# A change to a kernel

A Trainium2 kernel in Tile for eight cores. Each change is traced through the code before it is run; then its result is given, and at the end why.

## The inputs

From the reference program:

~~~python
kernel_name = 'mk_xattn_seq_d1_seqx_r8_4beb77'
~~~

The reference program's inputs, by name, type and shape, before any split over the cores:

~~~text
x: bfloat16 [16, 64, 128]
ctx_1024: bfloat16 [16, 64, 128]
L0_xattn_sa_wq: bfloat16 [128, 128]
L0_xattn_sa_bq: bfloat16 [128]
L0_xattn_sa_wk: bfloat16 [128, 128]
L0_xattn_sa_bk: bfloat16 [128]
L0_xattn_sa_wv: bfloat16 [128, 128]
L0_xattn_sa_bv: bfloat16 [128]
L0_xattn_sa_wo: bfloat16 [128, 128]
L0_xattn_sa_bo: bfloat16 [128]
L0_xattn_ca_wq: bfloat16 [128, 128]
L0_xattn_ca_bq: bfloat16 [128]
L0_xattn_ca_wk: bfloat16 [128, 128]
L0_xattn_ca_bk: bfloat16 [128]
L0_xattn_ca_wv: bfloat16 [128, 128]
L0_xattn_ca_bv: bfloat16 [128]
L0_xattn_ca_wo: bfloat16 [128, 128]
L0_xattn_ca_bo: bfloat16 [128]
L0_xattn_ln1_g: bfloat16 [128]
L0_xattn_ln1_b: bfloat16 [128]
L0_xattn_ln2_g: bfloat16 [128]
L0_xattn_ln2_b: bfloat16 [128]
L0_xattn_ln3_g: bfloat16 [128]
L0_xattn_ln3_b: bfloat16 [128]
L0_xattn_router_w: bfloat16 [128, 8]
L0_xattn_router_b: bfloat16 [8]
L0_xattn_e_w1: bfloat16 [8, 128, 512]
L0_xattn_e_b1: bfloat16 [8, 512]
L0_xattn_e_w2: bfloat16 [8, 512, 128]
L0_xattn_e_b2: bfloat16 [8, 128]
~~~

## The kernel

This version passes the check below.

~~~python
import contextlib
from concourse import bass, mybir
from concourse.libnrt import TRN2_NUM_CORES_PER_NODE as NODE
from concourse.libnrt import PhysicalAddress, get_dma_mask_from_physical, logical_to_physical_core_id
BF = mybir.dt.bfloat16
F32 = mybir.dt.float32
U32 = mybir.dt.uint32
ALU = mybir.AluOpType
ACTF = mybir.ActivationFunctionType
AX = mybir.AxisListType
ET = mybir.EngineType
CORES = ("core_a", "core_b", "hbm")
NEG = -1.0e30
SCALE = float(8.0**-0.5)
EPS = 1e-5
EPS_HI = 167 * 2.0**-24
def input_shard_spec():
    return {"x": (CORES, None, None), "ctx_1024": (CORES, None, None)}
def kernel(tc, ins, outs):
    nc = tc.nc
    out = outs[0]
    P = {k.removeprefix("L0_xattn_"): v for k, v in ins.items()}
    mm = nc.tensor.matmul
    V, A = nc.vector, nc.scalar
    with contextlib.ExitStack() as st:
        sb = st.enter_context(tc.sbuf_pool(name="sb", bufs=1))
        ps = st.enter_context(tc.psum_pool(name="ps", bufs=1))
        def T(shape, dt, name):
            return sb.tile(shape, dt, name=name, tag=name)
        B = [ps.tile([128, 512], F32, name=f"bank{i}", tag=f"bank{i}") for i in range(8)]
        st.enter_context(tc.manual_schedule(engines={ET.PE, ET.DVE, ET.Activation, ET.SP, ET.Pool}))
        A.preload_act_table_set("natural_log_exp_and_others")
        x_sb = T([128, 128], BF, "x_sb")
        ctx_sb = T([128, 128], BF, "ctx_sb")
        W = {n: T([128, 128], BF, "w_" + n) for n in
             ["sa_wq", "sa_wk", "sa_wv", "sa_wo", "ca_wq", "ca_wk", "ca_wv", "ca_wo"]}
        ROWS = {"sa_bq": ("vq", 0), "sa_bv": ("vv", 0), "sa_bo": ("vc", 0), "ln1_g": ("vc", 1), "ln1_b": ("vc", 2),
                "ca_bo": ("vd", 2), "ca_bq": ("vc", 4), "ca_bv": ("vw", 0), "ln2_g": ("vd", 0), "ln2_b": ("vd", 1),
                "ln3_g": ("ve", 0), "ln3_b": ("ve", 1)}
        VT = {n: T([128, 128], BF, n) for n in ("vq", "vv", "vc", "vw", "vd", "ve")}
        rb = T([128, 8], BF, "rb")
        b2 = T([128, 128], BF, "b2")
        GROUPS = [range(1, 6), range(6, 8)]
        every = [T([32, len(g), 512], BF, f"every{i}") for i, g in enumerate(GROUPS)]
        b1 = T([128, 512], BF, "b1")
        w1 = T([128, 8, 512], BF, "w1")
        w2 = T([128, 8, 4, 128], BF, "w2")
        rw = T([128, 8], BF, "rw")
        junk = T([128, 128], BF, "junk")
        ident = T([128, 128], BF, "ident")
        maskS = T([128, 64], BF, "maskS")
        iota8 = T([128, 8], F32, "iota8")
        nc.gpsimd.memset(ident[:], 1.0)
        V.memset(maskS[:], 0.0)
        nc.gpsimd.affine_select(out=ident[:], in_=ident[:], pattern=[[1, 128]], compare_op=ALU.is_equal, fill=0.0,
                                base=0, channel_multiplier=-1)
        for r in (slice(0, 64), slice(64, 128)):
            nc.gpsimd.affine_select(out=maskS[r, :], in_=maskS[r, :], pattern=[[-1, 64]], compare_op=ALU.is_ge,
                                    fill=NEG, base=0, channel_multiplier=1)
        V.memset(junk[:], 0.0)
        for n in ("vv", "vq", "vc", "vw"):
            V.memset(VT[n][:], 0.0)
        bs = T([128, 9], F32, "bs")
        V.memset(bs[:, 6:8], 0.0)
        V.memset(bs[:, 8:9], 128 * EPS)
        ones = T([128, 128], BF, "ones")
        epsr = T([128, 128], BF, "epsr")
        inner = T([128, 4], F32, "inner")
        innerb = T([128, 4], BF, "innerb")
        V.tensor_reduce(out=inner[:], in_=ident[:].rearrange("p (g i e) -> p i g e", g=4, i=4), axis=AX.XY, op=ALU.add)
        V.tensor_copy(out=innerb[:], in_=inner[:])
        half16 = T([128, 16], BF, "half16")
        onesRS = T([128, 64], BF, "onesRS")
        V.memset(half16[:], 0.0)
        V.memset(onesRS[:], 0.0)
        for h2 in range(2):
            V.memset(half16[64 * h2 : 64 * h2 + 64, 8 * h2 : 8 * h2 + 8], 1.0)
            for i2 in range(2):
                c0 = 32 * i2 + 16 * i2 + 8 * h2
                V.memset(onesRS[64 * h2 : 64 * h2 + 64, c0 : c0 + 8], 1.0)
        V.memset(ones[:], 1.0)
        V.memset(epsr[:], 0.0)
        V.memset(epsr[0:1, :], EPS_HI)
        V.memset(epsr[32:33, :], EPS - EPS_HI)
        mean = T([128, 128], BF, "mean")
        V.memset(mean[:], 1.0 / 128)
        nident = T([128, 128], BF, "nident")
        V.tensor_scalar(out=nident[:], in0=ident[:], scalar1=-1.0, scalar2=None, op0=ALU.mult)
        center = T([128, 128], BF, "center")
        V.tensor_tensor(out=center[:], in0=ident[:], in1=mean[:], op=ALU.subtract)
        v4s = T([128, 8, 2, 32], BF, "sa_v4")
        v4c = T([128, 8, 2, 32], BF, "ca_v4")
        combT = T([128, 128], BF, "combT")
        combb = T([128, 128], BF, "combb")
        def row_to_cols(o, name, n, start, stop):
            t, i = ROWS[name]
            mm(o, lhsT=VT[t][:], rhs=ident[:, i : i + 1].broadcast_to([128, n]), start=start, stop=stop,
               skip_group_check=True)
        def row_to_rows(o, name, start, stop):
            t, i = ROWS[name]
            mm(o, lhsT=ident[:, i : i + 1].broadcast_to([128, 128]), rhs=VT[t][:], start=start, stop=stop,
               skip_group_check=True)
        def load_w(name, eng=nc.sync):
            eng.dma_start(out=W[name][:], in_=P[name][:, :])
        def load_v(name, eng=nc.gpsimd):
            t, i = ROWS[name]
            eng.dma_start(out=VT[t][i : i + 1, :], in_=P[name].rearrange("(o d) -> o d", o=1))
        nc.sync.dma_start(out=x_sb[:], in_=P["x"].rearrange("b s d -> (b s) d"))
        load_w("sa_wk")
        load_w("sa_wq")
        load_v("sa_bq", nc.sync)
        nc.sync.dma_start(out=ctx_sb[:], in_=P["ctx_1024"].rearrange("b s d -> (b s) d"))
        load_w("sa_wv")
        load_w("ca_wk")
        load_w("sa_wo")
        load_w("ca_wq")
        load_w("ca_wv")
        load_w("ca_wo")
        nc.sync.dma_start(out=w1[:], in_=P["e_w1"].rearrange("e d f -> d e f"))
        for n in ("sa_bv", "sa_bo", "ln1_g", "ln1_b"):
            load_v(n)
        def warm(bank, n, w=4, c0=0, start=True):
            for _ in range(n):
                mm(bank[:, c0 : c0 + w * 128], lhsT=junk[:], rhs=junk[:, None, :].broadcast_to([128, w, 128]),
                   start=start, stop=True, skip_group_check=True)
        def warm_half(bank, n):
            for _ in range(n):
                mm(bank[0:64, 0:128], lhsT=junk[:, 0:64], rhs=junk[:], start=True, stop=True, skip_group_check=True)
        half = [slice(0, 64), slice(64, 128)]
        def T2(dt, name):
            return [T([128, 64], dt, f"{name}{i}") for i in range(2)]
        def reciprocals(R, pfx):
            lr, rr = T2(F32, pfx + "lr"), T2(F32, pfx + "rr")
            for i in range(2):
                A.activation(lr[i][:], R[:, half[i]], ACTF.Ln)
            for i in range(2):
                A.activation(rr[i][:], lr[i][:], ACTF.Exp, scale=-1.0)
            return rr
        def halves(ap):
            return ap.rearrange("d (b k) -> d b k", b=2)
        def dup(src, d):
            nc.gpsimd.tensor_copy(out=d[:], in_=halves(src)[:, :, None, :].broadcast_to([128, 2, 2, 64]))
        def kbd_v(t, kbd, i, n):
            V.tensor_tensor(out=kbd[:, :, i:n, :],
                            in0=halves(t[:, 0:128])[:, :, None, :].broadcast_to([128, 2, n - i, 64]),
                            in1=innerb[:, None, i:n, None].broadcast_to([128, 2, n - i, 64]), op=ALU.mult)
        def kbd_a(t, kbd, i):
            A.activation(kbd[:, :, i, :], halves(t[:, 0:128]), ACTF.Copy, scale=inner[:, i : i + 1])
        def v_mm(t, dup, w, b, bbs=range(2)):
            for bb in bbs:
                o = t[:, bb * 128 : bb * 128 + 128]
                mm(o, lhsT=dup[:, bb, :, :].rearrange("d t k -> d (t k)"), rhs=W[w][:], start=(bb == 0), stop=False,
                   skip_group_check=True)
                row_to_rows(o, b, False, bb == 1)
        def v_evac(t, v4):
            src = t[:, 0:256].rearrange("p (bg i c) -> p bg i c", bg=8, i=2)
            for i2 in range(2):
                V.tensor_tensor(out=v4[:, :, i2, i2 * 16 : i2 * 16 + 16], in0=src[:, :, i2, :],
                                in1=half16[:, None, :].broadcast_to([128, 8, 16]), op=ALU.mult)
        def causal(BG, ST):
            for c0 in (0, 256):
                for g in range(4):
                    r = slice(64 * (g % 2), 64 * (g % 2) + 64)
                    for hf in range(2):
                        a, b = (ident[r, r], maskS[r, :]) if c0 == 0 else (maskS[r, :], ident[r, r])
                        t = (ST if c0 else BG)[g]
                        mm(t[64 * hf : 64 * hf + 64, c0 : c0 + 256], lhsT=a,
                           rhs=b[:, None, :].broadcast_to([64, 4, 64]), start=(c0 == 0 or g == 0), stop=False,
                           tile_position=(64 * (g % 2), 64 * hf), skip_group_check=True)
        def scores(BG, qT, kbd, first=()):
            for bb in range(2):
                for g in range(4):
                    r = slice(32 * g, 32 * g + 32)
                    mm(BG[g][64 * bb : 64 * bb + 64, 0:256], lhsT=qT[r, 64 * bb : 64 * bb + 64],
                       rhs=kbd[r, bb, :, :].rearrange("d i k -> d (i k)"), start=(g in first), stop=True,
                       tile_position=(32 * g, 64 * bb), skip_group_check=True)
        def scores_t(ST, qT, kbd, first=()):
            for i2 in range(2):
                for bb in range(2):
                    for g in range(4):
                        r = slice(32 * g, 32 * g + 32)
                        c0 = 256 + 128 * i2 + 64 * bb
                        mm(ST[g][:, c0 : c0 + 64], lhsT=kbd[r, bb, 2 * i2 : 2 * i2 + 2, :].rearrange("d i k -> d (i k)"),
                           rhs=qT[r, 64 * bb : 64 * bb + 64], start=(g in first and i2 + bb == 0), stop=False,
                           tile_position=(32 * g, 0), skip_group_check=True)
        def softmax_max(BG, m, g):
            V.tensor_reduce(out=m[:, 4 * g : 4 * g + 4], in_=BG[g][:, 0:256].rearrange("p (i k) -> p i k", i=4),
                            axis=AX.X, op=ALU.max)
        def softmax_exp(ST, m, pT, g):
            for i2 in range(2):
                for h2 in range(2):
                    h = 4 * g + 2 * i2 + h2
                    c0 = 256 + 128 * i2
                    mm(ST[g][64 * h2 : 64 * h2 + 64, c0 : c0 + 128], lhsT=m[:, h : h + 1].broadcast_to([128, 64]),
                       rhs=nident[:], start=False, stop=True, skip_group_check=True)
            A.activation(pT[:, g, :, :].rearrange("p i n -> p (i n)"), ST[g][:, 256:512], ACTF.Exp, scale=SCALE)
        def pv_r(R, pT, g):
            q = slice(32 * g, 32 * g + 32)
            for i2 in range(2):
                mm(R[q, 0:128], lhsT=onesRS[:, i2 * 32 : i2 * 32 + 32], rhs=pT[:, g, i2, :],
                   start=(i2 == 0), stop=(i2 == 1), tile_position=(0, 32 * g))
        def pv_o(O, pT, v4, g):
            q = slice(32 * g, 32 * g + 32)
            for bb in range(2):
                for i2 in range(2):
                    mm(O[q, bb * 64 : bb * 64 + 64], lhsT=v4[:, bb * 4 + g, i2, :],
                       rhs=pT[:, g, i2, bb * 64 : bb * 64 + 64], start=(i2 == 0 and bb == 0),
                       stop=(i2 == 1 and bb == 1), tile_position=(0, 32 * g), skip_group_check=True)
        def out_mean(w, pfx):
            s = T([128, 1], F32, pfx + "s")
            u = T([128, 128], BF, pfx + "u")
            A.activation(u[:], w[:], ACTF.Copy, scale=-1.0 / 128, accum_out=s[:])
            return s
        def center_w(w, s, pfx):
            c = T([128, 128], BF, pfx + "c")
            A.activation(c[:], w[:], ACTF.Identity, bias=s[:])
            return c
        BG = B[0:4]
        ST = [B[5], *B[1:4]]
        warm(B[4], 1)
        causal(BG, ST)
        warm(B[4], 1, 2)
        xT = T([128, 128], BF, "xT")
        xTd = T([128, 2, 2, 64], BF, "xTd")
        mm(B[4][:, 0:128], lhsT=x_sb[:], rhs=ident[:], start=True, stop=True)
        V.tensor_copy(out=xT[:], in_=B[4][:, 0:128])
        warm(B[7], 1)
        dup(xT[:], xTd)
        for n in ("ca_bq", "ca_bv"):
            load_v(n)
        nc.gpsimd.memset(b1[:], 0.0)
        nc.gpsimd.dma_start(out=b1[0:8, :], in_=P["e_b1"][:, :])
        nc.gpsimd.dma_start(out=rw[:], in_=P["router_w"][:, :])
        for kp in (B[5], B[6]):
            mm(kp[:, 0:128], lhsT=W["sa_wk"][:], rhs=xT[:], start=(kp is B[6]), stop=True, skip_group_check=True)
        mm(B[7][:, 0:128], lhsT=W["sa_wq"][:], rhs=xT[:], start=True, stop=False, skip_group_check=True)
        row_to_cols(B[7][:, 0:128], "sa_bq", 128, False, True)
        warm(B[4], 1)
        kbd = T([128, 2, 4, 64], BF, "sa_kbd")
        kbd_v(B[5], kbd, 0, 3)
        kbd_a(B[6], kbd, 3)
        qT = T([128, 128], BF, "sa_qT")
        A.copy(out=qT[:], in_=B[7][:, 0:128])
        V.memset(v4s[:], 0.0)
        for t in (VT["vd"], VT["ve"], rb):
            V.memset(t[:], 0.0)
        scores(BG, qT, kbd)
        m = T([128, 16], BF, "sa_m")
        pT = T([128, 4, 2, 128], BF, "sa_pT")
        softmax_max(BG, m, 0)
        scores_t(ST, qT, kbd)
        for g in range(1, 4):
            softmax_max(BG, m, g)
        swo_mean = out_mean(W["sa_wo"], "swo")
        v_mm(B[4], xTd, "sa_wv", "sa_bv")
        softmax_exp(ST, m, pT, 0)
        softmax_exp(ST, m, pT, 1)
        mm(B[6][:, 0:128], lhsT=ctx_sb[:], rhs=ident[:], start=True, stop=True)
        cT = T([128, 128], BF, "cT")
        cTd = T([128, 2, 2, 64], BF, "cTd")
        V.tensor_copy(out=cT[:], in_=B[6][:, 0:128])
        softmax_exp(ST, m, pT, 2)
        v_evac(B[4], v4s)
        softmax_exp(ST, m, pT, 3)
        swoc = center_w(W["sa_wo"], swo_mean, "swo")
        dup(cT[:], cTd)
        for n in ("ln2_g", "ln2_b", "ca_bo", "ln3_g", "ln3_b"):
            load_v(n)
        nc.gpsimd.dma_start(out=rb[0:1, :], in_=P["router_b"].rearrange("(o d) -> o d", o=1))
        nc.gpsimd.memset(w2[0:1, 0, 0, 0:1], 0.0)
        nc.sync.dma_start(out=w2[:], in_=P["e_w2"].rearrange("e (p c) d -> p e c d", c=4))
        nc.gpsimd.memset(b2[:], 0.0)
        nc.gpsimd.dma_start(out=b2[0:8, :], in_=P["e_b2"][:, :])
        nc.gpsimd.memset(combb[:], 0.0)
        for t in every:
            nc.gpsimd.memset(t[:], 0.0)
        nc.gpsimd.iota(iota8[:], pattern=[[1, 8]], base=0, channel_multiplier=0, allow_small_or_imprecise_dtypes=True)
        mm(B[6][:, 128:256], lhsT=W["ca_wk"][:], rhs=cT[:], start=True, stop=True)
        mm(B[0][:, 0:8], lhsT=VT["vc"][:], rhs=ident[:, 0:8], start=True, stop=False, skip_group_check=True)
        for g in range(3):
            pv_r(B[5], pT, g)
        pv_o(B[7], pT, v4s, 0)
        pv_o(B[7], pT, v4s, 1)
        pv_r(B[5], pT, 3)
        pv_o(B[7], pT, v4s, 2)
        pv_o(B[7], pT, v4s, 3)
        cols = T([128, 8], F32, "cols")
        V.tensor_copy(out=cols[:], in_=B[0][:, 0:8])
        SBO, G1, B1 = (cols[:, i : i + 1] for i in range(3))
        ckbd = T([128, 2, 4, 64], BF, "ca_kbd")
        kbd_v(B[6][:, 128:256], ckbd, 0, 2)
        colb = T([128, 1], BF, "colb")
        V.tensor_copy(out=colb[:], in_=B1)
        rT = T([128, 128], BF, "rT")
        V.tensor_scalar(out=rT[:], in0=xT[:], scalar1=SBO, scalar2=None, op0=ALU.add)
        kbd_v(B[6][:, 128:256], ckbd, 2, 4)
        y = [B[4][:, 0:64], B[0][:, 256:320]]
        mm(B[2][:, 0:1], lhsT=W["ca_wq"][:], rhs=colb[:], start=True, stop=True, skip_group_check=True)
        for i in range(2):
            mm(y[i], lhsT=center[:], rhs=rT[:, half[i]], start=True, stop=False, skip_group_check=True)
        bqc = T([128, 1], BF, "bqc")
        V.tensor_tensor(out=bqc[:], in0=B[2][:, 0:1], in1=cols[:, 4:5], op=ALU.add)
        warm(B[1], 1)
        CST = [B[6], *B[1:4]]
        scores_t(CST, bqc[:].broadcast_to([128, 128]), ckbd, range(4))
        rr = reciprocals(B[5], "sa_")
        oT = T2(BF, "sa_oT")
        for i in range(2):
            V.tensor_tensor(out=oT[i][:], in0=B[7][:, half[i]], in1=rr[i][:], op=ALU.mult)
        wqg = T([128, 128], BF, "wqg")
        V.tensor_scalar(out=wqg[:], in0=W["ca_wq"][:], scalar1=G1, scalar2=None, op0=ALU.mult)
        sq, lg, rs = T2(BF, "n1sq"), T2(F32, "n1lg"), T2(F32, "n1rs")
        vr = [B[5][:, 0:64], B[7][:, 256:320]]
        ycb = T([128, 128], BF, "ycb")
        for i in range(2):
            mm(y[i], lhsT=swoc[:], rhs=oT[i][:], start=False, stop=True, skip_group_check=True)
            A.activation(sq[i][:], y[i], ACTF.Square)
            V.tensor_copy(out=ycb[:, half[i]], in_=y[i])
        for i in range(2):
            mm(vr[i], lhsT=ones[:], rhs=epsr[:, half[i]], start=True, stop=False, skip_group_check=True)
        warm(B[5], 2, 1, 128, False)
        for i in range(2):
            mm(vr[i], lhsT=mean[:], rhs=sq[i][:], start=False, stop=True, skip_group_check=True)
        for i in range(2):
            A.activation(lg[i][:], vr[i], ACTF.Ln)
        for i in range(2):
            A.activation(rs[i][:], lg[i][:], ACTF.Exp, scale=-0.5)
        V.memset(v4c[:], 0.0)
        qp = B[4][:, 128:256]
        mm(qp, lhsT=wqg[:], rhs=ycb[:], start=True, stop=True)
        v_mm(B[5], cTd, "ca_wv", "ca_bv")
        scores(BG, bqc[:].broadcast_to([128, 128]), ckbd, (0,))
        cqT = T([128, 128], BF, "ca_qT")
        for i in range(2):
            V.tensor_tensor(out=cqT[:, half[i]], in0=qp[:, half[i]], in1=rs[i][:], op=ALU.mult)
        v_evac(B[5], v4c)
        scores(BG, cqT, ckbd)
        m = T([128, 16], BF, "ca_m")
        pT = T([128, 4, 2, 128], BF, "ca_pT")
        softmax_max(BG, m, 0)
        scores_t(CST, cqT, ckbd)
        mm(B[7][:, 256:260], lhsT=VT["vd"][:], rhs=ident[:, 0:4], start=True, stop=True, skip_group_check=True)
        warm(B[5], 1, 3)
        warm(B[5], 1, 2)
        for g in range(1, 4):
            softmax_max(BG, m, g)
        cwoc = center_w(W["ca_wo"], out_mean(W["ca_wo"], "cwo"), "cwo")
        for g in range(4):
            softmax_exp(CST, m, pT, g)
            if g < 3:
                warm_half(B[5], 2)
        cols2 = T([128, 4], F32, "cols2")
        V.tensor_copy(out=cols2[:], in_=B[7][:, 256:260])
        G2, B2, CBO = (cols2[:, i : i + 1] for i in range(3))
        colb2 = T([128, 1], BF, "colb2")
        V.tensor_copy(out=colb2[:], in_=B2)
        xg = T([128, 128], F32, "xg")
        for i in range(2):
            V.scalar_tensor_tensor(out=xg[:, half[i]], in0=y[i], scalar=G1, in1=rs[i][:], op0=ALU.mult, op1=ALU.mult)
        rT = T([128, 128], BF, "crT")
        V.tensor_scalar(out=rT[:], in0=xg[:], scalar1=CBO, scalar2=B1, op0=ALU.add, op1=ALU.add)
        O, R = B[6], B[5]
        for g in range(4):
            pv_r(R, pT, g)
            pv_o(O, pT, v4c, g)
        H = [B[0], B[1], B[2], B[3], B[5], B[6], B[0], B[3]]
        def h_bias(e, chunks=range(4)):
            for c in chunks:
                mm(H[e][:, c * 128 : c * 128 + 128], lhsT=b1[:, c:512:4], rhs=ident[:, e : e + 1].broadcast_to([128, 128]),
                   start=(c == 0), stop=False, skip_group_check=True)
                if e == 0:
                    mm(H[e][:, c * 128 : c * 128 + 128], lhsT=w1[:, e, c:512:4], rhs=colb2[:].broadcast_to([128, 128]),
                       start=False, stop=False, skip_group_check=True)
        ahead = [(e, c) for e in range(6) for c in range(4)]
        def fill(n):
            for _ in range(min(n, len(ahead))):
                e, c = ahead.pop(0)
                h_bias(e, (c,))
        lnb = T([128, 256], F32, "lnb")
        y2 = [B[7][:, 0:64], B[4][:, 0:64]]
        vr = [B[5][:, 0:64], B[6][:, 0:64]]
        lg, rs2 = T2(F32, "n2lg"), T2(F32, "n2rs")
        oT, sq = (T2(BF, n) for n in ("n2oT", "n2sq"))
        for i in range(2):
            mm(y2[i], lhsT=center[:], rhs=rT[:, half[i]], start=True, stop=False, skip_group_check=True)
        for i, n in enumerate(("ln3_g", "ln3_b")):
            row_to_rows(B[7][:, 256 + i * 128 : 384 + i * 128], n, False, True)
        fill(5)
        rr = reciprocals(R, "ca_")
        for i in range(2):
            V.tensor_tensor(out=oT[i][:], in0=O[:, half[i]], in1=rr[i][:], op=ALU.mult)
        for i in range(2):
            mm(y2[i], lhsT=cwoc[:], rhs=oT[i][:], start=False, stop=True, skip_group_check=True)
            A.activation(sq[i][:], y2[i], ACTF.Square)
            mm(vr[i], lhsT=ones[:], rhs=epsr[:, half[i]], start=True, stop=False)
            if i == 0:
                fill(1)
        V.tensor_copy(out=lnb[:], in_=B[7][:, 256:512])
        fill(3)
        mm(vr[0], lhsT=mean[:], rhs=sq[0][:], start=False, stop=True)
        fill(2)
        mm(vr[1], lhsT=mean[:], rhs=sq[1][:], start=False, stop=True)
        for i in range(2):
            A.activation(lg[i][:], vr[i], ACTF.Ln)
        for i in range(2):
            A.activation(rs2[i][:], lg[i][:], ACTF.Exp, scale=-0.5)
        A.preload_act_table(ACTF.Gelu)
        rt = B[4][:, 256:264]
        mm(rt, lhsT=colb2[:].broadcast_to([128, 128]), rhs=rw[:], start=True, stop=False, skip_group_check=True)
        mm(rt, lhsT=ident[:, 0:1].broadcast_to([128, 128]), rhs=rb[:], start=False, stop=False, skip_group_check=True)
        fill(24)
        x2T = T([128, 128], BF, "x2T")
        for i in range(2):
            V.scalar_tensor_tensor(out=x2T[:].rearrange("d (t q) -> d q t", t=4)[:, 16 * i : 16 * i + 16, :],
                                   in0=y2[i].rearrange("d (q t) -> d q t", t=4), scalar=G2,
                                   in1=rs2[i][:].rearrange("d (q t) -> d q t", t=4), op0=ALU.mult, op1=ALU.mult)
        mm(rt, lhsT=x2T[:], rhs=rw[:], start=False, stop=True, skip_group_check=True)
        x2Tb = T([128, 128], BF, "x2Tb")
        V.tensor_scalar(out=x2Tb[:], in0=x2T[:], scalar1=B2, scalar2=None, op0=ALU.add)
        hT = T([128, 8, 4, 128], BF, "hT")
        def h_mm(e):
            for c in range(4):
                mm(H[e][:, c * 128 : c * 128 + 128], lhsT=w1[:, e, c:512:4], rhs=(x2T if e < 1 else x2Tb)[:], start=False, stop=(c == 3),
                   skip_group_check=True)
        def gelu(e, cs=range(4)):
            c0, c1 = cs[0], cs[-1] + 1
            A.activation(hT[:, e, c0:c1, :].rearrange("p c t -> p (c t)"), H[e][:, 128 * c0 : 128 * c1], ACTF.Gelu)
        E = [B[4], B[1], B[2], B[1], B[4], B[5], B[6], B[0]]
        def eo_mm(e):
            for c in range(4):
                mm(E[e][:, 0:128], lhsT=hT[:, e, c, :], rhs=w2[:, e, c, :], start=(c == 0), stop=(c == 3))
        mx = T([128, 8], F32, "mx")
        ix = T([128, 8], U32, "ix")
        ixf = T([128, 8], F32, "ixf")
        df = T([128, 8], F32, "df")
        th = T([128, 8], F32, "th")
        rec = T([128, 8], F32, "rec")
        sm = T([128, 4], F32, "sm")
        th2 = T([128, 1], F32, "th2")
        oh = T([128, 2, 8], F32, "oh")
        mp = T([128, 2, 8], F32, "mp")
        comb = T([128, 8], F32, "comb")
        acc = [T([128, 128], F32, f"acc{i}") for i in range(3)]
        def accumulate(e, a, b):
            src, c = E[e][:, 0:128], comb[:, e : e + 1]
            if b is None:
                V.tensor_scalar(out=a[:], in0=src, scalar1=c, scalar2=None, op0=ALU.mult)
            else:
                V.scalar_tensor_tensor(out=a[:], in0=src, scalar=c, in1=b[:], op0=ALU.mult, op1=ALU.add)
        def onehot(j):
            V.tensor_scalar(out=oh[:, j, :], in0=iota8[:], scalar1=ixf[:, j : j + 1], scalar2=0.5, op0=ALU.is_equal,
                            op1=ALU.mult)
        V.max(out=mx[:], in_=rt)
        V.tensor_scalar(out=df[:], in0=mx[:], scalar1=-1.0, scalar2=mx[:, 0:1], op0=ALU.mult, op1=ALU.add)
        V.max_index(out=ix[:], in_max=mx[:], in_values=rt)
        V.tensor_copy(out=ixf[:], in_=ix[:])
        A.activation(th[:], df[:], ACTF.Tanh, scale=0.5)
        h_mm(0)
        h_mm(1)
        h_mm(2)
        h_mm(3)
        h_mm(4)
        x2p = B[7][:, 0:128]
        mm(x2p, lhsT=x2Tb[:], rhs=ident[:], start=True, stop=False, skip_group_check=True)
        gelu(0)
        gelu(1)
        gelu(2)
        V.tensor_scalar(out=rec[:], in0=th[:], scalar1=1.0, scalar2=None, op0=ALU.add)
        onehot(0)
        V.reciprocal(out=rec[:], in_=rec[:])
        onehot(1)
        V.tensor_reduce(out=sm[:, 0:1], in_=rec[:], axis=AX.X, op=ALU.add)
        V.tensor_scalar(out=sm[:, 1:2], in0=rec[:, 1:2], scalar1=-1.0, scalar2=1.0, op0=ALU.mult, op1=ALU.add)
        V.tensor_tensor(out=mp[:, 0, :], in0=oh[:, 0, :], in1=oh[:, 1, :], op=ALU.add)
        V.tensor_scalar(out=sm[:, 2:3], in0=sm[:, 0:1], scalar1=2.0, scalar2=-8.0, op0=ALU.mult, op1=ALU.add)
        V.tensor_tensor(out=mp[:, 1, :], in0=oh[:, 0, :], in1=oh[:, 1, :], op=ALU.subtract)
        V.reciprocal(out=sm[:, 3:4], in_=sm[:, 2:3])
        V.tensor_tensor(out=sm[:, 0:1], in0=sm[:, 1:2], in1=sm[:, 3:4], op=ALU.mult)
        A.activation(th2[:], sm[:, 0:1], ACTF.Tanh)
        V.scalar_tensor_tensor(out=comb[:], in0=mp[:, 1, :], scalar=th2[:], in1=mp[:, 0, :], op0=ALU.mult, op1=ALU.add)
        nc.gpsimd.tensor_copy(out=combb[:, 0:8], in_=comb[:])
        h_mm(5)
        h_bias(6)
        h_mm(6)
        for e in range(3):
            eo_mm(e)
        for e in range(3, 6):
            gelu(e)
        accumulate(0, acc[0], None)
        mm(B[7][:, 128:256], lhsT=combb[:], rhs=ident[:], start=False, stop=True, skip_group_check=True)
        h_bias(7)
        h_mm(7)
        accumulate(1, acc[1], None)
        V.tensor_copy(out=combT[:], in_=B[7][:, 128:256])
        accumulate(2, acc[0], acc[0])
        mm(x2p, lhsT=combT[:], rhs=b2[:], start=False, stop=True, skip_group_check=True)
        V.tensor_tensor(out=acc[1][:], in0=x2p, in1=acc[1][:], op=ALU.add)
        gelu(6)
        gelu(7, range(2))
        gelu(7, range(2, 4))
        A.preload_act_table_set("natural_log_exp_and_others")
        for e in range(3, 8):
            eo_mm(e)
            accumulate(e, acc[1 - e % 2], acc[1 - e % 2])
        V.tensor_tensor(out=acc[2][:], in0=acc[0][:], in1=acc[1][:], op=ALU.add)
        a = acc[2]
        ba = T([128, 2], F32, "ba")
        V.bn_stats(out=bs[:, 0:6], in_=a[:])
        V.bn_aggr(out=ba[:], in_=bs[:])
        l3 = T([128, 1], F32, "l3")
        r3 = T([128, 1], F32, "r3")
        A.activation(l3[:], ba[:, 1:2], ACTF.Ln)
        A.activation(r3[:], l3[:], ACTF.Exp, scale=-0.5)
        yg = T([128, 128], F32, "yg")
        V.scalar_tensor_tensor(out=yg[:], in0=a[:], scalar=ba[:, 0:1], in1=lnb[:, 0:128], op0=ALU.subtract,
                               op1=ALU.mult)
        mine = T([128, 128], BF, "mine")
        V.scalar_tensor_tensor(out=mine[:], in0=yg[:], scalar=r3[:], in1=lnb[:, 128:256], op0=ALU.mult, op1=ALU.add)
        with tc.collective(replica_groups=[list(range(8))], shared_outs=[t[:] for t in every], sems=2) as cc:
            for arm in tc.SwitchCoreId([ET.Pool], n=4 * NODE):
                rank = arm.logical % 8
                first = (arm.logical - rank) % NODE
                phys = [logical_to_physical_core_id(first + r, arm.node_id_4 & 1, trn_type="TRN2") for r in range(8)]
                assert phys[rank] == arm.pa.phys
                to = PhysicalAddress.from_phys(phys[0])
                legal = [get_dma_mask_from_physical(p, phys[0]) for p in phys]
                if rank == 0:
                    cc.wait_entry_barrier(synchronizes=[t[:] for t in every])
                    for t, g, recv in zip(every, GROUPS, cc.sems):
                        cc.wait_inc(recv, sum(legal[r].bit_count() for r in g), acquire=[t[:]])
                    continue
                t, g, recv = next(i for i in zip(every, GROUPS, cc.sems) if rank in i[1])
                engines = [i for i in range(16) if legal[rank] >> i & 1]
                cc.remote_dma_fused([
                    bass.RemoteDMATransfer(
                        dma_engine_mask=sum(1 << i for i in engines[j::4]),
                        srcs=[mine[32 * j : 32 * j + 32, :]],
                        dsts=[bass.Dst(t[:, rank - g[0], 128 * j : 128 * j + 128], rid=to.rid, pnc=to.pnc,
                                       write_sem=recv.sem)],
                    ) for j in range(4)
                ])
        rows = out[:, :, :].rearrange("b s d -> (b s) d")
        nc.sync.dma_start(out=rows[0:128, :].rearrange("(q t) d -> t q d", t=4), in_=mine[:])
        for t, g in zip(every, GROUPS):
            nc.sync.dma_start(out=rows[128 * g[0] : 128 * g[-1] + 128, :].rearrange("(r p t) d -> p r (t d)", r=len(g), t=4),
                              in_=t[:])
~~~

## The check

Each version is built for the chip and then run in the instruction-level simulator with its race detector on. The run must end, and the outputs must be finite and agree with the reference within bounds. A version can fail by a data race, a semaphore race, a deadlock, NaN or inf, wrong values, a read of memory that it has not written, or a refusal by the build. The simulator fills memory that was never written with NaN and refuses most reads of bytes that still belong to an earlier tile. Tile gives a tile its slot at its first write; tiles of one tag take their slots in the order in which the code first writes them, while other ready work may be reordered; a deadlock over slots is found when the kernel is built. The race detector takes semaphore waits and drains, with what follows from them, as order. Queue order serves between TensorE's matmuls and transposes, except in the row-tile case below; on another engine it does not order a compute instruction's write after an earlier compute instruction's read, whatever the distance. It also counts as data races, when nothing orders them, two engines on one PSUM bank and 32-partition quadrant, reads included; two matmuls from different row tiles of one tiling mode into one bank and quadrant; and two Pool instructions in which different Q7 cores both read or both write the same 16 partitions, the cores being counted from each operand's start partition. A wait on an engine's compute instruction covers its earlier compute instructions. Most reads of SBUF or PSUM bytes last written under another tensor's name are refused, padding included.

## Change 1, to the kernel above

~~~diff
--- before.py
+++ after.py
@@ -183,9 +183,14 @@
                         mm(ST[g][:, c0 : c0 + 64], lhsT=kbd[r, bb, 2 * i2 : 2 * i2 + 2, :].rearrange("d i k -> d (i k)"),
                            rhs=qT[r, 64 * bb : 64 * bb + 64], start=(g in first and i2 + bb == 0), stop=False,
                            tile_position=(32 * g, 0), skip_group_check=True)
-        def softmax_max(BG, m, g):
-            V.tensor_reduce(out=m[:, 4 * g : 4 * g + 4], in_=BG[g][:, 0:256].rearrange("p (i k) -> p i k", i=4),
-                            axis=AX.X, op=ALU.max)
+        def softmax_max(BG, m):
+            S = [t[:, 0:256].rearrange("p (i k) -> p i k", i=4) for t in BG]
+            for g in range(2, 4):
+                mh = T([128, 4, 32], BF, f"maxh{g}")
+                nc.gpsimd.tensor_tensor(out=mh[:], in0=S[g][:, :, 0:32], in1=S[g][:, :, 32:64], op=ALU.max)
+                S[g] = mh[:]
+            for g in range(4):
+                V.tensor_reduce(out=m[:, 4 * g : 4 * g + 4], in_=S[g], axis=AX.X, op=ALU.max)
         def softmax_exp(ST, m, pT, g):
             for i2 in range(2):
                 for h2 in range(2):
@@ -247,10 +252,8 @@
         scores(BG, qT, kbd)
         m = T([128, 16], BF, "sa_m")
         pT = T([128, 4, 2, 128], BF, "sa_pT")
-        softmax_max(BG, m, 0)
         scores_t(ST, qT, kbd)
-        for g in range(1, 4):
-            softmax_max(BG, m, g)
+        softmax_max(BG, m)
         swo_mean = out_mean(W["sa_wo"], "swo")
         v_mm(B[4], xTd, "sa_wv", "sa_bv")
         softmax_exp(ST, m, pT, 0)
@@ -337,13 +340,11 @@
         scores(BG, cqT, ckbd)
         m = T([128, 16], BF, "ca_m")
         pT = T([128, 4, 2, 128], BF, "ca_pT")
-        softmax_max(BG, m, 0)
         scores_t(CST, cqT, ckbd)
         mm(B[7][:, 256:260], lhsT=VT["vd"][:], rhs=ident[:, 0:4], start=True, stop=True, skip_group_check=True)
         warm(B[5], 1, 3)
         warm(B[5], 1, 2)
-        for g in range(1, 4):
-            softmax_max(BG, m, g)
+        softmax_max(BG, m)
         cwoc = center_w(W["ca_wo"], out_mean(W["ca_wo"], "cwo"), "cwo")
         for g in range(4):
             softmax_exp(CST, m, pT, g)
~~~

### Trace

1. The hunks in order.
   - Hunk 1 replaces `softmax_max(BG, m, g)` by `softmax_max(BG, m)`. It builds four views `S` of `BG[g][:, 0:256]` shaped [128, 4, 64]. For g = 2 and 3 it adds an SBUF tile `mh` of [128, 4, 32] bf16 named `maxh2` or `maxh3`, and a `nc.gpsimd.tensor_tensor` with op max from the two halves of `S[g]` into `mh`. It then reduces all four on VectorE into `m`.
   - Hunk 2 (self-attention) drops the early call for g = 0 and the loop, and makes one call after `scores_t(ST, qT, kbd)`.
   - Hunk 3 (cross-attention) does the same after the two `warm(B[5], ...)` calls.

2. Where do the new Pool operands live? `B = [ps.tile([128, 512], F32, name=f"bank{i}", tag=f"bank{i}") for i in range(8)]` takes its tiles from `ps`, opened with `tc.psum_pool(name="ps", bufs=1)`. `BG = B[0:4]`, so BG[2] is `bank2` and BG[3] is `bank3`, both PSUM. `S = [t[:, 0:256].rearrange(...) for t in BG]` makes views only, with no copy to SBUF. For g = 2, `in0=S[2][:, :, 0:32]` is an access pattern on bank2 with shape [128, 4, 32], step 64 between groups; `in1=S[2][:, :, 32:64]` is the same pattern 32 fp32 words on. For g = 3 both lie in bank3. Each added instruction therefore has two PSUM inputs and an SBUF output.

3. Is that operand legal on GpSimd? The instruction is `nc.gpsimd.tensor_tensor(out=mh[:], in0=S[g][:, :, 0:32], ...)`, with the engine written out, so nothing reroutes it to VectorE or ScalarE. The Trainium skill's PSUM page states that GpSimd has no read or write port to PSUM, and that any GpSimd op with a PSUM operand fails the back end's verifier. The access is therefore illegal by engine and memory, whatever the schedule.

4. Does any other Pool instruction in the kernel read PSUM, which would put this reading of the code in doubt? The Pool copies are `dup(src, d)`, called with `xT[:]` and `cT[:]`, both SBUF tiles filled from PSUM by `V.tensor_copy` first; `nc.gpsimd.tensor_copy(out=combb[:, 0:8], in_=comb[:])` is SBUF to SBUF. The remaining Pool work consists of memsets, affine_selects, the iota and DMAs, all on SBUF tiles or DRAM. The change brings in the first Pool reads of PSUM.

5. Which run meets the instruction? Both calls of `softmax_max` are plain Python calls during construction, outside any conditional. The self-attention call emits two such Pool instructions (bank2, bank3) and the cross-attention call two more. None depends on data or on the core.

6. Would the arithmetic hold if the operand were allowed? In `S[2]`, group i covers columns 64i to 64i+63. The first trip's halves are 0..31 and 32..63, a middle group i = 2 gives 128..159 and 160..191, and the last gives 192..223 and 224..255. The pairwise max over 32 columns followed by `tensor_reduce` over axis X gives [128, 4], matching `m[:, 8:12]` and `m[:, 12:16]`. Rounding to bf16 before the second max changes nothing beyond what writing to bf16 `m` already does, since rounding is monotone. The max values are sound.

7. Is every column the views read written? `causal` and `scores` cover 0..255 of BG[2] and BG[3] on both partition halves: `mm(BG[g][64 * bb : 64 * bb + 64, 0:256], ...)` for bb = 0 and 1. Each `mh` is written whole, 4 × 32 elements, before the reduce reads it. No unwritten bytes are read.

8. Do the tiles clash? `T` uses `tag=name` with bufs = 1, so `maxh2` and `maxh3` are each requested twice, once per attention. The second request shares the slot of the first. The first pair's last reader is the self-attention `tensor_reduce`; the cross-attention Pool write comes later and is a tracked write after read, for which Tile emits the wait. The order of first writes is maxh2, maxh3, then maxh2, maxh3 again, with no later use of the old tiles, so no slot cycle appears. The extra space is two tiles of 256 bytes per partition.

9. What of the removed early reduce? `softmax_max(BG, m, 0)` stood before `scores_t`. With the self-attention's `ST = [B[5], *B[1:4]]`, bank 0 receives no scores_t writes, so the reduce of BG[0] is merely later. Banks 1 to 3 were already reduced after `scores_t` in the passing code. `softmax_exp` reads `m` only after the call, as before. In cross-attention `CST = [B[6], *B[1:4]]` likewise leaves bank 0 alone. No wait of substance leaves with the moved line.

10. Could another failure precede the refusal? The two Pool reads of bank2 and bank3 follow matmuls on the same tiles, which Tile would order by dependency, so no bank conflict is needed to explain a failure. An operand check comes during construction or lowering, ahead of any simulated race or value. Whether the builder's own assertion or the back end's verifier speaks first is not visible in the printed lines, but either one is a refusal.

11. Weighing: the PSUM operands of `nc.gpsimd.tensor_tensor` are certain on every schedule and are met before execution; tags, coverage, arithmetic and the moved reduce close cleanly. The forecast is that the build will refuse the kernel because a GpSimd instruction reads PSUM.

Verdict before the run: the build refuses it (chance of passing: 2 in 100).

### Result

The version was refused by the build.

~~~text
AssertionError: tensor_tensor: in0 and in1 cannot both be in PSUM; an instruction reads at most one non-scalar input from PSUM (copy one to SBUF first)
~~~

## Trying a fix

Step 2 places `in0` and `in1` of `nc.gpsimd.tensor_tensor` in `bank2` or `bank3`, both PSUM, the pair the message refuses; step 3 bars Pool from either. Copying one is therefore not enough. ScalarE must copy both halves to SBUF; Pool then keeps its pairwise max.

~~~diff
--- before.py
+++ after.py
@@ -184,9 +184,12 @@
                            rhs=qT[r, 64 * bb : 64 * bb + 64], start=(g in first and i2 + bb == 0), stop=False,
                            tile_position=(32 * g, 0), skip_group_check=True)
+        smx = [T([128, 4, 64], BF, f"maxs{g}") for g in range(2, 4)]
+        hmx = [T([128, 4, 32], BF, f"maxh{g}") for g in range(2, 4)]
         def softmax_max(BG, m):
             S = [t[:, 0:256].rearrange("p (i k) -> p i k", i=4) for t in BG]
             for g in range(2, 4):
-                mh = T([128, 4, 32], BF, f"maxh{g}")
-                nc.gpsimd.tensor_tensor(out=mh[:], in0=S[g][:, :, 0:32], in1=S[g][:, :, 32:64], op=ALU.max)
+                sc, mh = smx[g - 2], hmx[g - 2]
+                A.copy(out=sc[:], in_=S[g])
+                nc.gpsimd.tensor_tensor(out=mh[:], in0=sc[:, :, 0:32], in1=sc[:, :, 32:64], op=ALU.max)
                 S[g] = mh[:]
             for g in range(4):
~~~

Both Pool inputs now lie in SBUF and start at partition 0. The bf16 copy is monotone, so `m` keeps its values. The four tiles take 1536 bytes per partition and serve both attentions without a slot change, with the dependencies tracked by Tile. The new ScalarE reads of `bank2` and `bank3` are ordered against TensorE by bank. What remains is a small risk that the build refuses max on Pool. Chance of passing: 87 in 100.

The patched version was refused by the build.

~~~text
AssertionError: tensor_tensor on nc.gpsimd: max with in0 dt.bfloat16, in1 dt.bfloat16 and out dt.bfloat16 has no Pool-engine datapath: with a floating-point out the Pool engine runs only pow, or add, subtract and mult on floating-point inputs (neuron-cc: NCC_IBIR766 "the Pool engine only supports pow/add/subtract/mult for float TensorTensor", or NCC_IXCG966 / NCC_IXCG083 when in0 is a 32- or 64-bit integer); use nc.vector.tensor_tensor
~~~

### A second try, on top of the first

The run shows the first fault gone: `in0` and `in1` now come from SBUF, and a second refusal that it hid appears. With a floating-point `out`, Pool's `tensor_tensor` runs only pow, add, subtract and mult, while change 1 wrote `op=ALU.max`. A repair needs the greater of a = columns 0..31 and b = columns 32..63 by permitted operations, so Pool forms b - a, ScalarE applies Relu, and Pool adds a. `m` is only the common shift inside `softmax_exp`, divided out through `pv_r`, so a bf16 rounding is harmless. The order matters under `NEG`: in a causal row b is masked wherever a is, so a kept a survives exactly when b is near -1e30. `nc.vector.tensor_tensor` would also build, but would take the pairwise step off Pool.

~~~diff
--- before.py
+++ after.py
@@ -191,5 +191,7 @@
                 sc, mh = smx[g - 2], hmx[g - 2]
                 A.copy(out=sc[:], in_=S[g])
-                nc.gpsimd.tensor_tensor(out=mh[:], in0=sc[:, :, 0:32], in1=sc[:, :, 32:64], op=ALU.max)
+                nc.gpsimd.tensor_tensor(out=mh[:], in0=sc[:, :, 32:64], in1=sc[:, :, 0:32], op=ALU.subtract)
+                A.activation(mh[:], mh[:], ACTF.Relu)
+                nc.gpsimd.tensor_tensor(out=mh[:], in0=mh[:], in1=sc[:, :, 0:32], op=ALU.add)
                 S[g] = mh[:]
             for g in range(4):
~~~

Subtract and add on bf16 are operations that the message allows, and the Trainium skill's ScalarE page lists relu in every table set. Both in-place steps name identical elements, and Tile orders Pool, ScalarE, Pool and VectorE on `mh`. Two masked halves give 0 plus about -1e30, which stays finite and below the kept columns. The remaining risks are the looser shift and a further build rule, both small. Chance of passing: 86 in 100.

The patched version passed the check.

The run confirms that the build takes the Pool subtract and add around ScalarE's Relu and that outputs stay within bounds; it was not run on a chip, and tested neither exactness of `m` nor any hunk alone. The patch cures the fault, giving up Pool's own max for eight added ScalarE instructions. "ScalarE must copy both halves" is too strong, since VectorE also reads PSUM; "Pool then keeps its pairwise max" was refuted.

## Why change 1 failed

The rule that decides the first refusal comes from the message: an instruction reads at most one non-scalar input from PSUM. The Trainium skill states the same limit for VectorE. Before the change, `V.tensor_reduce` read one PSUM tensor. The hidden second rule limits Pool's floating-point `tensor_tensor` to pow, add, subtract and mult, wherever its inputs lie. The old lines took their max on VectorE.

On a chip. The build refuses this version, so no program exists and nothing reaches a chip.

The trace in hindsight. The outcome was reached by a rule other than the one reported. Step 2 had the deciding fact, "two PSUM inputs and an SBUF output", but step 3 took it to the GpSimd port rule. Step 11 names "because a GpSimd instruction reads PSUM" as the reason; that breach is real by the skill, yet was not the assertion that fired.

Step 10's open doubt, whether "the builder's own assertion or the back end's verifier" speaks first, is settled: the assertion. Step 6 asked whether the arithmetic would hold, but not whether Pool has the operation, and the first try's run showed that it does not. Steps 6 to 9, on values and tiles, were not run for this version; the patched version passed with other arithmetic and with tiles shared by both attentions.

To carry over. When a change adds an instruction that reads PSUM, such as a pairwise `tensor_tensor` on two views of one bank or of two, count the non-scalar PSUM inputs of each new instruction, and check both whether its engine can reach PSUM and whether that engine runs the operation on that dtype.
